# A Mamba-2 layer and a gated MLP with block-quantised weights

A Trainium2 kernel in raw Bass, and a series of changes to it. Each change is traced through the code, then its result is given.

The kernel walks 4096 tokens in `NBLK` = 9 blocks of 512, the first and last of them half empty, and runs the Mamba layer of one block beside the MLP of the block before it. Each engine follows its own step lists: `FIRST` fills the pipeline, `ORDER` is the repeated part, and `LAST` drains it. The PE writes three PSUM banks in rotation for Mamba, three for the MLP's gate and up products, and two for the down product, while the DVE, the scalar engine and the Pool read and write the SBUF tiles. The sync engine loads tokens, stores results and spreads the decay rows over all partitions through a DRAM buffer. Semaphores with running counts, most of them computed by `count`, order the steps, and `bank_read` holds a PE write until the bank's previous content has been read.

## The inputs

The reference program's inputs, by name, type and shape:

~~~text
L0_attn_u: float32 [4, 1024, 256]
L0_attn_in_proj_kernel: float32 [256, 1288]
L0_attn_conv1d_weight: float32 [768, 4]
L0_attn_conv1d_bias: float32 [768]
L0_attn_dt_bias: float32 [8]
L0_attn_A_log: float32 [8]
L0_attn_D: float32 [8]
L0_attn_norm_weight: float32 [512]
L0_attn_out_proj_kernel: float32 [512, 256]
L0_ffn_gate_W_packed: int32 [2048, 128]
L0_ffn_gate_scales: float32 [2048, 8]
L0_ffn_up_W_packed: int32 [2048, 128]
L0_ffn_up_scales: float32 [2048, 8]
L0_ffn_down_W_packed: int32 [256, 1024]
L0_ffn_down_scales: float32 [256, 64]
~~~

## The kernel

This version passes the check below. Parts that the changes do not touch are left out, as marked.

~~~python
from contextlib import ExitStack
import numpy as np
import concourse.bass as bass
from concourse import mybir
ALU = mybir.AluOpType
ACT = mybir.ActivationFunctionType
F32 = mybir.dt.float32
F32R = mybir.dt.float32r
F16 = mybir.dt.float16
BF16 = mybir.dt.bfloat16
I32 = mybir.dt.int32
U8 = mybir.dt.uint8
P = 128
BATCH, SEQ, DM = 4, 1024, 256
HEADS, HD, DI, NSTATE, TAPS = 8, 64, 512, 128, 4
CONV = DI + 2 * NSTATE
ZX = 2 * DI + 2 * NSTATE + HEADS
XBC = DI + HEADS
MLP, SBLK = 2048, 32
EPS = 1e-5
BLK = 512
NBLK = BATCH * SEQ // BLK + 1
SUB = 256
CH = 128
KD = DM // P
KI = DI // P
CT = CONV // P
NT = MLP // P
TT = BLK // P
TINY = 1e-30
LOW_SIGN_HIGH_SIZE = (1 << 12) + (1 << 21)
HIGH_SIGN_LOW_SIZE = (1 << 24) + (1 << 9)
TOP = -(1 << 31)
CODE_SCALE = 2.0 ** 14
PIECE = 512
PIECES = MLP // PIECE
MATS = 3
PASSES = ((0, 0), (0, 1), (1, 0))
MAMBA_BANKS = dict(xt=("xt",), cs=("cs",), ip=("ip",), z=("z",), gb=("gb",),
                   xtr=("xtr",), yo=("yo",), yd=("yd",), st=("st",), yt=("yt",), out=("out",))
FFN_BANKS = dict(x1t=("x1t",), gu=("gate", "up"))
ORDER = {
    "pe": """
        gu:0< cs:0 gu:1< ct:0 gu:2< dn:0< gu:3< dn:1< dn:2< xtr:0 gu:4< gb:0 yo:0 gu:5<
        dn:3< yd:0 st:0 gu:6< yt:0 xtr:1 dn:4< out:0 yo:1 dn:5< yd:1 st:1 xt:1 gu:7< yt:1 ip:3 gu:8< dn:6< out:1
        z:3 z:4 dn:7< ip:4 gu:9< cs:1 ip:5 gu:10< dn:8< z:5 ct:1 gu:11< dn:9< gb:1
        gu:12< dn:10< yo:2 xtr:2 xt:0> gu:13< yd:2 st:2 dn:11< yt:2 dn:12< xtr:3 out:2 yo:3 yd:3 gu:14< st:3
        dn:13< yt:3 gu:15< x1t:0 out:3 z:0> z:1> dn:14< dn:15< ip:0> ip:1> x1t:1 z:2> ip:2>""",
    "act": """
        silu:0 gelu:0< gelu:1< split:0< split:1< gelu:2< silu:1 split:2< gate:2 gelu:3< silu:2 exps:0
        decay_matrix:0 decay_matrix:1 decay_matrix:2 split:3< gelu:4< decay_matrix:3 gb_copy:0 split:4< gelu:5<
        square:0 yt_split:0 split:5< gelu:6< split:6< xn_split:1 square:1 gelu:7< yt_split:1 split:7< taps:3
        gelu:8< split:8< dt_bias:1 gate:3 gate:4 silu:3 taps:4 gelu:9< gelu:10< split:9< taps:5 silu:4 gate:5
        silu:5 split:10< gelu:11< exps:1 split:11< decay_matrix:4 decay_matrix:5 decay_matrix:6 decay_matrix:7
        gb_copy:1 gelu:12< xn_split:0> split:12< gelu:13< yt_split:2 square:2 split:13< gelu:14< square:3
        yt_split:3 gelu:15< split:14< split:15< gate:0> x1_split:0 gate:1> dt_bias:0> taps:0> taps:1> x1_split:1
        taps:2>""",
    "dve": """
        decays:0 inter:0< inter:1< conv:1 inter:2< sums:0 conv:2 decay_sums:0 decay_sums:1 decay_sums:2 inter:3<
        xdt:0 stats1:1 gb_copy:0 decay_sums:3 decayed_products:0 xn:1 inter:4< yoff:0 ydiag:0 decayed_products:1
        state:0 inter:5< yt_split:0 inter:6< xdt:1 stats2:0 yoff:1 ln2:0 ydiag:1 xn_split:1 state:1 inter:7<
        yt_split:1 x1n:0 conv:3 inter:8< stats2:1 dt_bias:1 ln2:1 softplus:1 conv:4 inter:9< decays:1 inter:10<
        stats1:0> conv:5 sums:1 decay_sums:4 decay_sums:5 decay_sums:6 gb_copy:1 xn:0> inter:11< decay_sums:7
        decayed_products:2 decayed_products:3 xdt:2 inter:12< yoff:2 inter:13< xn_split:0> ydiag:2 state:2
        yt_split:2 xdt:3 stats2:2 yoff:3 ln2:2 ydiag:3 state:3 inter:14< x1n:1 yt_split:3 inter:15< x1n:2
        stats2:3 dt_bias:0> ln2:3 fin:0< x1n:3 x1_split:0 conv:0> x1_split:1 softplus:0> ln4:0<""",
    "pool": """
        split:0< split:1< split:2< xdt:0 split:3< stats1:1 yoff:0 split:4< split:5< split:6< stats2:0 xdt:1
        yoff:1 ln2:0 split:7< split:8< stats2:1 split:9< stats1:0> split:10< split:11< xdt:2 ln2:1 yoff:2
        split:12< split:13< xdt:3 stats2:2 yoff:3 ln2:2 split:14< split:15< stats2:3 ln2:3 fin:0<""",
}
FIRST = {
    "pe": """
        xt:1 ip:3 z:3 z:4 ip:4 ip:5 cs:1 z:5 ct:1 gb:1 yo:2 xtr:2 st:2 xt:0> yd:2 yt:2
        xtr:3 out:2 yo:3 yd:3 st:3 yt:3 out:3 z:0> z:1> ip:0> ip:1> x1t:1 ip:2> z:2> cs:0> gu:0 ct:0>         gu:1 gb:0> xtr:0> gu:2 dn:0 gu:3 yo:0> yd:0> st:0> dn:1 dn:2 yt:0> xtr:1> gu:4 gu:5
# ... lines 76 to 85 left out
        silu:0> silu:1> silu:2> exps:0> split:0 decay_sums:0> decay_matrix:0> decay_sums:1> decay_matrix:1>
        gelu:1 split:1 gelu:2 gb_copy:0> split:2 decay_sums:2> decay_matrix:2> decay_sums:3> decay_matrix:3>
        gelu:3 square:0> split:3 yt_split:0> gelu:4 split:4 gelu:5 split:5 xn_split:1> gelu:6 yt_split:1>
        square:1> split:6 gelu:7 split:7 gelu:8 split:8 taps:3> gelu:9 gate:3> gate:4> dt_bias:1> taps:4>
        gelu:10 silu:3> split:9 taps:5> split:10 silu:4> gate:5> silu:5> decay_sums:4> decay_matrix:4>
        decay_sums:5> exps:1> decay_matrix:5> decay_sums:6> decay_matrix:6> decay_sums:7> decay_matrix:7>
        gelu:11 gelu:12 split:11 gb_copy:1> split:12 xn_split:0>> gelu:13 square:2> yt_split:2> split:13 gelu:14
        gelu:15 split:14 yt_split:3> x1_split:0> split:15 square:3> gate:0>> gate:1>> taps:0>> dt_bias:0>>
        x1_split:1> taps:1>> taps:2>>""",
    "dve": """
        stats1:1 xn:1 wi_split:0 wo_split:0 rates:0 dq:0 wo_lo:0 dq:1 scale:0 stats1:0> scale:1 xn:0> dq:2
        xn_split:1 scale:2 dl:1 dq:3 dq:4 scale:3 scale:4 dt_bias:1 dq:5 conv:3 dl:4 scale:5 softplus:1 conv:4
        decays:1 conv:5 sums:1 dq:6 dl:5 dq:7 dq:8 dq:9 dl:3 gb_copy:1 scale:6 decayed_products:2 xdt:2 yoff:2
        dl:2 decayed_products:3 ydiag:2 state:2 xn_split:0> scale:7 dq:10 xdt:3 yt_split:2 dl:0 dq:11 scale:8
        scale:9 yoff:3 stats2:2 ydiag:3 ln2:2 dl:7 yt_split:3 scale:10 state:3 stats2:3 scale:11 dt_bias:0>
        ln2:3 dl:6 x1n:2 x1n:3 conv:0> softplus:0> x1_split:1 conv:1> decays:0> conv:2> sums:0> dl:10 inter:0
        dl:8 dl:11 dl:9 gb_copy:0> inter:1 decayed_products:0> inter:2 xdt:0> yoff:0> ydiag:0> state:0> inter:3
        stats1:1> xdt:1> yt_split:0> xn:1> inter:4 decayed_products:1> inter:5 yoff:1> stats2:0> ydiag:1> ln2:0>
        yt_split:1> inter:6 state:1> xn_split:1> inter:7 inter:8 stats2:1> dt_bias:1> ln2:1> inter:9 conv:3>
        softplus:1> conv:4> inter:10 decays:1> conv:5> sums:1> stats1:0>> gb_copy:1> decayed_products:2> xn:0>>
        decayed_products:3> inter:11 xdt:2> inter:12 yoff:2> xn_split:0>> ydiag:2> state:2> inter:13 x1n:0>
        x1n:1> yt_split:2> inter:14 xdt:3> yoff:3> stats2:2> ydiag:3> ln2:2> yt_split:3> state:3> inter:15
        x1n:2> stats2:3> dt_bias:0>> ln2:3> x1_split:0> x1n:3> conv:0>> fin:0 x1_split:1> softplus:0>> ln4:0""",
    "pool": """
        stats1:1 wi_split:0 stats1:0> xdt:2 yoff:2 xdt:3 yoff:3 stats2:2 ln2:2 stats2:3 ln2:3 split:0 split:1
        xdt:0> split:2 yoff:0> split:3 stats1:1> xdt:1> split:4 yoff:1> split:5 stats2:0> split:6 split:7
        split:8 ln2:0> stats2:1> stats1:0>> split:9 split:10 xdt:2> yoff:2> split:11 split:12 ln2:1> split:13
        xdt:3> yoff:3> stats2:2> ln2:2> split:14 stats2:3> ln2:3> split:15 fin:0""",
}
LAST = {
    "pe": """
        gu:0< gu:1< gu:2< dn:0< gu:3< dn:1< gu:4< dn:2< gu:5< dn:3< gu:6< dn:4< gu:7< dn:5< gu:8< dn:6< gu:9< dn:7< gu:10< dn:8< gu:11< dn:9< gu:12< dn:10< gu:13< dn:11< gu:14< dn:12< gu:15< dn:13< dn:14< dn:15<""",
# ... lines 118 to 124 left out
SUMS_ON_ACT = ((0, 1), (1, 0), (1, 1))
# ... lines 126 to 135 left out
ORDER, FIRST, LAST = parse(ORDER), parse(FIRST), parse(LAST)
PER_HALF = dict(stats1=1, xn=1, xt=1, xn_split=1, dt_bias=1, softplus=1, cs=1,
# ... lines 138 to 141 left out
AWAY = dict(before=-1, this=0, next=1, after=2)
def there(name, k, i):
    if not isinstance(i, int):
        return True
    if name in PER_HALF and (i, k // PER_HALF[name]) in ((0, 0), (NBLK - 1, 1)):
        return False
    return 0 <= i < NBLK
def tiles(f):
    if isinstance(f, int) and f in (0, NBLK - 1):
        return range(TT // 2, TT) if f == 0 else range(TT // 2)
    return range(TT)
def halves(f):
    return slice(tiles(f)[0] // 2, tiles(f)[-1] // 2 + 1)
def columns(f):
    return slice(CH * tiles(f)[0], CH * (tiles(f)[-1] + 1))
def iteration_steps(engine):
    return ORDER[engine]
def bank_uses(banks):
    return [(use, k, whose, name) for name, k, whose in iteration_steps("pe") for use in banks.get(name, ())]
def build(nc, u, in_proj, conv_w, conv_b, dt_bias_in, a_log, d_skip, norm_w, out_proj,
          packed, scales, out):
    ctx = ExitStack()
    with ctx:
        def sb(name, shape, dt=F32, stack=ctx):
            return stack.enter_context(nc.sbuf_tensor(name, shape, dt))
        def sem(name):
            return ctx.enter_context(nc.semaphore(name))
# ... lines 169 to 245 left out
        mb = [ctx.enter_context(nc.psum_tensor(f"mb{b}", [P, 512], F32)) for b in range(3)]
        fb = [ctx.enter_context(nc.psum_tensor(f"fb{b}", [P, 512], F32)) for b in range(3)]
        db = [ctx.enter_context(nc.psum_tensor(f"db{b}", [P, 512], F32)) for b in range(2)]
# ... lines 249 to 281 left out
            var4=1, rstd4=1, d_read=1, outs=2,
            ln1_link=4, dt_link=12, conv_link=30, out_link=24, fin_link=3)
        s = {name: sem("s_" + name) for name in per_block}
        whole = ("gate", "up", "gelu", "inter", "hi", "lo", "down", "var4", "rstd4", "d_read", "fin_link")
        def count(name, i, k):
            absent = 0 if name in whole else per_block[name] // 2
            return i * per_block[name] - absent + (k + 1)
        def wait_before(eng, name, i, k):
            value = count(name, i, k)
            if not isinstance(value, int) or value > 0:
                eng.wait_ge(s[name], value)
        m_uses, f_uses = bank_uses(MAMBA_BANKS), bank_uses(FFN_BANKS)
        read_by = dict(xt="xnt", ip="tap", cs="ct_read", z="sz", gb="gbs",
                       xtr="skip", yo="t1", yd="ydiag", st="state", yt="yts", out="attn",
                       x1t="x1ts", gate="gelu", up="inter")
        m_bank = {use[:2]: mb[n % 3] for n, use in enumerate(m_uses)}
        f_bank = {use[:2]: fb[n % 3] for n, use in enumerate(f_uses)}
        def drive(eng, engine, do, prologue):
            def run(steps, i, par):
                for name, k, whose in steps:
                    away = AWAY[whose]
                    if there(name, k, i + away):
                        do[name](i + away, par if away % 2 == 0 else 1 - par, k)
            prologue()
            run(FIRST[engine], 0, 0)
# ... lines 307 to 309 left out
        rows = nc.dram_tensor("rows", (2, 2 * HEADS, CH), F32, kind="Internal").ap()
        def halves_before(i, j):
            return 2 * i + j - 1
        u_v = u.rearrange("b (h c p) d -> (b h) p c d", c=2, p=P)
        o_v = out.rearrange("b (h c p) d -> (b h) p c d", c=2, p=P)
        def per_head(ap):
            return ap.rearrange("p (h q) -> p h q", h=HEADS)
        def spread_heads(ap):
            return ap.unsqueeze(2).broadcast_to([P, HEADS, HD])
        def weight_piece(mat, part, c0):
            if mat < 2:
                return (wg, wu)[mat][:, part, :, c0:c0 + PIECE].rearrange("p e (g n) -> p e g n", n=DM)
            n0 = 2 * (c0 // DM)
            return wd[:, part, n0:n0 + 2 * PIECE // DM, :].rearrange("p (g e) n -> p e g n", e=2)
# ... lines 324 to 329 left out
        def words(q):
            return flat(q, 0, 0).bitcast(I32)
        def scale_of(q):
            return flat(q, 0, 1)
        def spread_of(q):
            return flat(q, 1, 0).bitcast(I32)
        def piece(q, part):
            return weight_piece(q % MATS, part, q // MATS * PIECE)
# ... lines 338 to 343 left out
        def by_half(ap, f):
            return ap[:, columns(f)].rearrange("p (h t) -> p h t", t=SUB)
        block = ctx.enter_context(nc.Block())
        @block.sync
        def _(sp):
            def load_x(i, j):
                src = u_v[bass.ds(i * 2 + (j - 1), 1)].rearrange("o p c d -> (o p) c d")
                sp.dma_start(xin[:, j, :, :], src).then_inc(x_loaded[j], 16)
            def next_x(i, j):
                if there("ln2", 2 * j + 1, i + 1) and (i, j) != (0, 0):
                    sp.wait_ge(s["attn"], count("attn", i, 2 * j + 1))
                    load_x(i + 1, j)
            def spread_rows(i, j):
                if not there("cs", j, i):
                    return
                n = halves_before(i, j)
                sp.wait_ge(s["cs_read"], count("cs_read", i, j))
                sp.dma_start(rows[n % 2], csr[0:2 * HEADS, :]).then_inc(rows_stored, 16)
                sp.wait_ge(rows_stored, 16 * n + 16)
                for c in range(2):
# ... lines 364 to 366 left out
                    else:
                        sp.wait_ge(s["yd"], count("yd", i, 2 * j + c - 2))
                    sp.dma_start(lmat[:, c, :, :].rearrange("p h l -> p (h l)"),
                                 rows[n % 2, HEADS * c:HEADS * c + HEADS, :].rearrange("h l -> (h l)").partition_broadcast(P)
# ... lines 371 to 375 left out
            for q in range(MATS * PIECES):
# ... lines 377 to 382 left out
                sp.dma_start(scale_of(q), scales[mat, :, c0:c0 + PIECE].unsqueeze(1)
                             .broadcast_to([8, SBLK // 2, PIECE])).then_inc(scales_loaded[q], 16)
            def store(f, par):
                for j in range(tiles(f)[0] // 2, tiles(f)[-1] // 2 + 1):
                    sp.wait_ge(s["outs"], count("outs", f, j))
                    dst = o_v[bass.ds(f * 2 + (j - 1), 1)].rearrange("o p c d -> (o p) c d")
                    sp.dma_start(dst, xb[:, par, 2 * j:2 * j + 2, :]).then_inc(out_stored, 16)
# ... lines 390 to 400 left out
                def link(ins):
                    n[0] += 1
                    ins.then_inc(setup, 1)
                    pool.wait_ge(setup, n[0])
# ... lines 405 to 414 left out
            def wi_split(i, par, _):
                pool.wait_ge(wi_hi, 3)
                pool.tensor_tensor(wi[:, 1, :, 0:DI], wi_raw[:, :, 0:DI], wi[:, 0, :, 0:DI].bitcast(F32),
                                   ALU.subtract).then_inc(wi_z_ready, 1)
            def rstd(name, dst, src, i, k):
                pool.wait_ge(s["var" + name], count("var" + name, i, k))
                pool.tensor_tensor(dst, src, neg_half[:, 0:src.shape[1]], ALU.pow).then_inc(s["rstd" + name], 1)
            def stats1(i, par, j):
                rstd("1", rs1[:], ve1[:], i, j)
            def xdt_(i, par, q):
                pool.wait_ge(s["ex"], count("ex", i, q // 2))
                pool.wait_ge(s["xdt"], count("xdt", i, q))
                pool.tensor_tensor(per_head(xdd[:]), per_head(xdt[:]), spread_heads(ex[:, q // 2, 1, q % 2, :]),
                                   ALU.mult).then_inc(s["xdd"], 1)
# ... lines 429 to 434 left out
            def stats2(i, par, q):
                rstd("2", rs2[:], ve2[:], i, q)
            def ln2(i, par, q):
                rstd("3", rs3[:, q:q + 1], ve3[:], i, q)
            def split(f, par, n):
                pool.wait_ge(s["hi"], count("hi", f, n))
                hs = halves(f)
                pool.tensor_tensor(hl[:, hs, n % 2, 1, :], hid[:, hs, n % 2, :], hl[:, hs, n % 2, 0, :].bitcast(F32),
                                   ALU.subtract).then_inc(s["lo"], 1)
            def fin(f, par, _):
                at = slice(tiles(f)[0], tiles(f)[-1] + 1)
                rstd("4", rs4[:, at], ve4[:, at], f, 0)
            drive(pool, "pool", dict(wi_split=wi_split, stats1=stats1, stats2=stats2, xdt=xdt_, yoff=yoff, ln2=ln2, split=split, fin=fin), consts)
        @block.scalar
        def _(act):
            def wi_split(i, par, _):
                act.wait_ge(wi_loaded[0], 16)
                act.activation(wi[:, 0, :, XBC:], wi_raw[:, :, DI:DI + CONV], ACT.Copy).then_inc(wi_hi, 1)
                act.activation(wi[:, 0, :, DI:XBC], wi_raw[:, :, DI + CONV:], ACT.Copy).then_inc(wi_hi, 1)
            def wi_z(i, par, _):
                act.wait_ge(wi_loaded[1], 16)
                act.activation(wi[:, 0, :, 0:DI], wi_raw[:, :, 0:DI], ACT.Copy).then_inc(wi_hi, 1)
            def rates(i, par, _):
                act.preload_act_table_set("natural_log_exp_and_others")
                act.wait_ge(small_loaded, 96)
                act.activation(a_neg[:], a_neg[:], ACT.Exp).then_inc(a_exp, 1)
            def wo_split(i, par, _):
                act.wait_ge(wo_scaled, 1)
                act.activation(wo[:, 0, :, :], wo_raw[:], ACT.Copy).then_inc(wo_hi, 1)
            def xn_split(i, par, j):
                act.wait_ge(s["xt"], count("xt", i, j))
                act.activation(xnt[:, 0, :, :], m_bank["xt", j][:], ACT.Copy).then_inc(s["xnt_hi"], 1)
# ... lines 467 to 472 left out
            def exps(i, par, j):
                act.wait_ge(s["sums"], count("sums", i, j))
                act.activation(ex[:, j].rearrange("p a c h -> p (a c h)"), ct_[:].rearrange("p a n -> p (a n)"),
                               ACT.Exp).then_inc(s["ex"], 1)
            def decay_sums(i, par, k):
                c, h0 = k // 2 % 2, 4 * (k % 2)
                act.wait_ge(s["sums"], count("sums", i, k // 4))
                for h in range(4):
                    r = HEADS * c + h0 + h
                    last = act.activation(lmat[:, c, h0 + h, :], lmat[:, c, h0 + h, :], ACT.Relu,
                                          bias=ct_[:, 0, r:r + 1], scale=-1.0)
                last.then_inc(s["upto_s"], 1)
# ... lines 485 to 501 left out
            def silu(i, par, k):
                pr = k % 3
                act.wait_ge(s["conv"], count("conv", i, k))
                act.activation(xc[:, 2 * pr:2 * pr + 2, :], xc[:, 2 * pr:2 * pr + 2, :], ACT.Silu).then_inc(s["xc"], 1)
# ... lines 506 to 514 left out
            def gb_copy(i, par, j):
                act.wait_ge(s["gm"], count("gm", i, j))
                act.activation(gb[:, 2:4, :].rearrange("p a l -> p (a l)"), m_bank["gb", j][:, SUB:],
                               ACT.Copy).then_inc(s["gbs"], 1)
            def square(i, par, q):
                act.wait_ge(s["y"], count("y", i, q))
                act.activation(t1[:], yg[:], ACT.Square, accum_out=ssq[:, q:q + 1]).then_inc(s["ssq"], 1)
            def yt_split(i, par, q):
                act.wait_ge(s["yt"], count("yt", i, q))
                act.activation(yt[:, 0, :, :].rearrange("p k t -> p (k t)"), m_bank["yt", q][:],
                               ACT.Copy).then_inc(s["yt_hi"], 1)
# ... lines 526 to 532 left out
            def gelu(f, par, n):
                act.wait_ge(s["gate"], count("gate", f, n))
                wait_before(act, "lo", f, n - 2)
                act.activation(hid[:, halves(f), n % 2, :], by_half(f_bank["gate", n], f),
                               ACT.Gelu_apprx_tanh).then_inc(s["gelu"], 1)
            def split(f, par, n):
                act.wait_ge(s["inter"], count("inter", f, n))
                wait_before(act, "down", f, n - 2)
                act.activation(hl[:, halves(f), n % 2, 0, :], hid[:, halves(f), n % 2, :], ACT.Copy).then_inc(s["hi"], 1)
            def dq(i, par, q):
# ... lines 543 to 545 left out
                act.activation(words(q), code, ACT.Copy, scale=float(HIGH_SIGN_LOW_SIZE),
                               bias=float(TOP)).then_inc(spread_out, 1)
            def dl(i, par, q):
                act.wait_ge(piece_f32, q + 1)
                act.activation(piece(q, 0), product(q), ACT.Copy).then_inc(piece_hi, 1)
# ... lines 551 to 560 left out
        def _(dve):
            def link(name, i, k, ins):
                ins.then_inc(s[name], 1)
                dve.wait_ge(s[name], count(name, i, k))
            def before_aggr(name, i, k, ins):
                link(name, i, k, ins)
                dve.memset(pause[:], 0.0)
            def wi_split(i, par, _):
                dve.wait_ge(wi_hi, 1)
                dve.tensor_tensor(wi[:, 1, :, XBC:], wi_raw[:, :, DI:DI + CONV],
                                  wi[:, 0, :, XBC:].bitcast(F32), ALU.subtract).then_inc(wi_ready, 1)
                dve.wait_ge(wi_hi, 2)
                dve.tensor_tensor(wi[:, 1, :, DI:XBC], wi_raw[:, :, DI + CONV:], wi[:, 0, :, DI:XBC].bitcast(F32),
                                  ALU.subtract).then_inc(wi_ready, 1)
            def rates(i, par, _):
                dve.wait_ge(a_exp, 1)
                dve.tensor_scalar(a_neg[:], a_neg[:], -1.0, None, ALU.mult).then_inc(a_ready, 1)
                dve.wait_ge(a_ready, 1)
                dve.wait_ge(consts_ready, 1)
# ... lines 580 to 585 left out
            def wo_lo(i, par, _):
                dve.wait_ge(wo_hi, 1)
                dve.tensor_tensor(wo[:, 1, :, :], wo_raw[:], wo[:, 0, :, :].bitcast(F32),
                                  ALU.subtract).then_inc(wo_ready, 1)
            def stats1(i, par, j):
                dve.wait_ge(x_loaded[j], i * 16 + 16 * j)
                x = xin[:, j, :, :]
# ... lines 593 to 599 left out
            def xn_(i, par, j):
                x = xin[:, j, :, :]
                dve.wait_ge(s["rstd1"], count("rstd1", i, j))
                wait_before(dve, "xt", i, j - 1)
                for c in range(2):
                    last = dve.tensor_scalar(xn[:, c, :], x[:, c, :], mv1[:, c, 0:1], rs1[:, c:c + 1],
                                             ALU.subtract, ALU.mult)
                last.then_inc(s["xn"], 1)
            def xn_split(i, par, j):
                dve.wait_ge(s["xnt_hi"], count("xnt_hi", i, j))
                dve.tensor_tensor(xnt[:, 1, :, :], m_bank["xt", j][:].rearrange("p (k t) -> p k t", k=KD),
                                  xnt[:, 0, :, :].bitcast(F32), ALU.subtract).then_inc(s["xnt"], 1)
            def dt_bias(i, par, j):
                for c in range(2):
# ... lines 614 to 618 left out
                dve.scalar_tensor_tensor(out=spn[:], in0=spa[:], scalar=-1.0, in1=spa[:], op0=ALU.mult,
                                         op1=ALU.min).then_inc(s["spn"], 1)
            def softplus(i, par, j):
                dve.wait_ge(s["softln"], count("softln", i, j))
                link("dt_link", i, 6 * j + 0, dve.tensor_scalar(spw[:], spe[:], 1.0, 1.0, ALU.add, ALU.subtract))
# ... lines 624 to 629 left out
                link("dt_link", i, 6 * j + 5, dve.scalar_tensor_tensor(out=dt_[:, j, :], in0=spa[:], scalar=0.0, in1=spr[:],
                                                              op0=ALU.max, op1=ALU.add))
                wait_before(dve, "cs", i, j - 1)
                dve.tensor_tensor(da[:, 0:2 * HEADS].rearrange("p (c h) -> p c h", c=2),
                                  dt_[:, j, :].rearrange("p (c h) -> p c h", c=2),
                                  a_neg[:].unsqueeze(1).broadcast_to([P, 2, HEADS]), ALU.mult).then_inc(s["da"], 1)
            def decays(i, par, j):
                dve.wait_ge(s["cs"], count("cs", i, j))
                wait_before(dve, "ct", i, j - 1)
                if halves_before(i, j) > 0:
                    dve.wait_ge(rows_stored, 16 * halves_before(i, j))
                dve.tensor_copy(csr[:], m_bank["cs", j][:, 0:CH]).then_inc(s["cs_read"], 1)
            def sums(i, par, j):
                wait_before(dve, "ex", i, j - 1)
                wait_before(dve, "upto_s", i, 4 * j - 1)
                dve.wait_ge(s["ct"], count("ct", i, j))
                dve.tensor_copy(ct_[:, 0, :], m_bank["cs", j][:, CH:CH + 2 * HEADS]).then_inc(s["ct_read"], 1)
                for c in range(2):
                    dve.wait_ge(rows_spread[c], 16 * halves_before(i, j) + 16)
                dve.tensor_copy(ct_[:, 2, :].rearrange("p (c h) -> p c h", c=2), lmat[:, :, :, CH - 1])
                dve.wait_ge(s["ct_read"], count("ct_read", i, j))
                dve.tensor_tensor(ct_[:, 1, :].rearrange("p (c h) -> p c h", c=2), lmat[:, :, :, CH - 1],
                                  ct_[:, 0, :].rearrange("p (c h) -> p c h", c=2), ALU.subtract).then_inc(s["sums"], 1)
            def decay_sums(i, par, k):
                c, h0 = k // 2 % 2, 4 * (k % 2)
                dve.wait_ge(s["sums"], count("sums", i, k // 4))
                for h in range(4):
                    r = HEADS * c + h0 + h
                    last = dve.tensor_scalar(lmat[:, c, h0 + h, :], lmat[:, c, h0 + h, :],
                                             ct_[:, 0, r:r + 1], 0.0, ALU.subtract, ALU.min)
                last.then_inc(s["upto_s"], 1)
            def gb_copy(i, par, j):
                dve.wait_ge(s["gb"], count("gb", i, j))
                if isinstance(i, int) and i == 0:
                    dve.wait_ge(wi_z_ready, 1)
                dve.tensor_tensor(gb[:, 0:2, :], m_bank["gb", j][:, 0:SUB].rearrange("p (c l) -> p c l", c=2),
                                  upto[:].unsqueeze(1).broadcast_to([P, 2, CH]), ALU.mult).then_inc(s["gm"], 1)
            def conv(i, par, k):
                pr, slot = k % 3, k % 2
                pair = slice(2 * pr, 2 * pr + 2)
                wait_before(dve, "hist", i, k - 2)
                dve.tensor_copy(raw[:, slot, :, 0:TAPS - 1], hist[:, pair, :]).then_inc(s["hin"], 1)
                dve.wait_ge(s["hin"], count("hin", i, k))
                dve.wait_ge(s["tap"], count("tap", i, k))
                at = {}
                for r, tap in enumerate((2, 1, 0)):
                    for e in range(2):
# ... lines 677 to 682 left out
                        at[e] = 5 * k + 2 * r + e
                        ins.then_inc(s["conv_link"] if 2 * r + e < 5 else s["conv"], 1)
                dve.wait_ge(s["conv"], count("conv", i, k))
                if par == 0 and k < 3:
                    last = dve.memset(hist[:, pair, :], 0.0)
                else:
                    last = dve.tensor_copy(hist[:, pair, :], raw[:, slot, :, SUB:SUB + TAPS - 1])
                last.then_inc(s["hist"], 1)
            def decayed_products(i, par, q):
                c = q % 2
                dve.wait_ge(s["lmat"], count("lmat", i, 2 * q + 1))
                dve.wait_ge(s["gm"], count("gm", i, q // 2))
                dve.tensor_tensor(lmat[:, c, :, :], lmat[:, c, :, :],
                                  gb[:, c, :].unsqueeze(1).broadcast_to([P, HEADS, CH]), ALU.mult).then_inc(s["m"], 1)
            def xdt_(i, par, q):
                c = q % 2
                ps = per_head(m_bank["xtr", q][:])
                wait_before(dve, "ssq", i, q - 1)
                dve.wait_ge(s["xtr"], count("xtr", i, q))
                dve.tensor_tensor(per_head(xdt[:]), ps, spread_heads(dt_[:, q // 2, 8 * c:8 * c + 8]), ALU.mult).then_inc(s["xdt"], 1)
                dve.tensor_tensor(per_head(yg[:]), ps, spread_heads(dsk[:]), ALU.mult).then_inc(s["skip"], 1)
            def yoff(i, par, q):
                c = q % 2
                dve.wait_ge(s["ex"], count("ex", i, q // 2))
                dve.wait_ge(s["yo"], count("yo", i, q))
                dve.tensor_tensor(per_head(t1[:]), per_head(m_bank["yo", q][:]), spread_heads(ex[:, q // 2, 0, c, :]),
                                  ALU.mult).then_inc(s["t1"], 1)
            def state_(i, par, q):
                dve.wait_ge(s["decayed"], count("decayed", i, q))
                dve.wait_ge(s["st"], count("st", i, q))
                if par == 0 and q == 1:
                    dve.memset(state[:], 0.0).then_inc(s["state"], 1)
                else:
                    dve.tensor_tensor(state[:], m_bank["st", q][:], state[:], ALU.add).then_inc(s["state"], 1)
            def ydiag(i, par, q):
                dve.wait_ge(s["yskip"], count("yskip", i, q))
                dve.wait_ge(s["yd"], count("yd", i, q))
                dve.tensor_tensor(yg[:], m_bank["yd", q][:], yg[:], ALU.add).then_inc(s["ydiag"], 1)
                dve.wait_ge(s["ydiag"], count("ydiag", i, q))
                dve.wait_ge(s["sz"], count("sz", i, 3 * (q // 2) + 2))
                dve.tensor_tensor(yg[:], yg[:], sz[:, q % 2, :], ALU.mult).then_inc(s["y"], 1)
            def yt_split(i, par, q):
                dve.wait_ge(s["yt_hi"], count("yt_hi", i, q))
                dve.tensor_tensor(yt[:, 1, :, :].rearrange("p k t -> p (k t)"), m_bank["yt", q][:],
                                  yt[:, 0, :, :].rearrange("p k t -> p (k t)").bitcast(F32),
                                  ALU.subtract).then_inc(s["yts"], 1)
            def stats2(i, par, q):
                ps = m_bank["out", q][:, 0:DM]
# ... lines 731 to 737 left out
            def ln2(i, par, q):
# ... lines 739 to 746 left out
                dve.wait_ge(s["attn"], count("attn", i, q))
                dve.tensor_scalar(x, x, mr2[:], None, ALU.subtract).then_inc(s["x1"], 1)
                dve.wait_ge(s["x1"], count("x1", i, q))
                before_aggr("out_link", i, 6 * q + 4, dve.bn_stats(st3[:], x))
                link("out_link", i, 6 * q + 5, dve.bn_aggr(mv3[:, q, :], st3[:]))
                dve.tensor_scalar(ve3[:], mv3[:, q, 1:2], EPS, CODE_SCALE ** -2, ALU.add, ALU.mult).then_inc(s["var3"], 1)
            def x1n_(f, par, t):
                dve.wait_ge(s["rstd3"], count("rstd3", f, t))
                dve.wait_ge(s["x1"], count("x1", f, t))
                wait_before(dve, "x1t", f, t // 2 - 1)
                dve.tensor_scalar(x1n[:, t % 2, :, :], xb[:, par, t, :].rearrange("p (n two) -> p two n", two=2),
                                  mv3[:, t, 0:1], rs3[:, t:t + 1], ALU.subtract, ALU.mult).then_inc(s["x1n"], 1)
            def x1_split(f, par, j):
                dve.wait_ge(s["x1t_hi"], count("x1t_hi", f, j))
                dve.tensor_tensor(x1t[:, j, 1, :, :], f_bank["x1t", j][:].rearrange("p (k t) -> p k t", k=KD),
                                  x1t[:, j, 0, :, :].bitcast(F32), ALU.subtract).then_inc(s["x1ts"], 1)
            def inter(f, par, n):
                dve.wait_ge(s["gelu"], count("gelu", f, n))
                dve.wait_ge(s["up"], count("up", f, n))
                dve.tensor_tensor(hid[:, halves(f), n % 2, :], by_half(f_bank["up", n], f), hid[:, halves(f), n % 2, :],
                                  ALU.mult).then_inc(s["inter"], 1)
            def fin(f, par, _):
                at = slice(tiles(f)[0], tiles(f)[-1] + 1)
# ... lines 770 to 777 left out
            def ln4(f, par, _):
# ... lines 779 to 787 left out
                for t in tiles(f):
                    x = xb[:, par, t, :]
                    last = dve.tensor_scalar(x, x, mr4[:, t:t + 1], None, ALU.subtract)
                    if t % 2:
                        last.then_inc(s["outs"], 1)
            def dq(i, par, q):
                w, spread = words(q), spread_of(q)
                dve.wait_ge(spread_out, 2 * q + 2)
                dve.tensor_scalar(spread, spread, 0x0E008000, TOP, ALU.bitwise_and, ALU.bitwise_or).then_inc(dve_dq, 1)
                dve.wait_ge(dve_dq, q + 1)
                dve.scalar_tensor_tensor(out=w, in0=w, scalar=TOP + 0x0E00, in1=spread, op0=ALU.bitwise_and,
                                         op1=ALU.bitwise_xor).then_inc(codes_ready, 1)
            def scale(i, par, q):
                dve.wait_ge(codes_ready, q + 1)
                dve.wait_ge(scales_loaded[q], 16)
# ... lines 803 to 806 left out
                last.then_inc(piece_f32, 1)
            def dl(i, par, q):
                dve.wait_ge(piece_hi, q + 1)
                dve.tensor_tensor(piece(q, 1), product(q), piece(q, 0).bitcast(F32),
                                  ALU.subtract).then_inc(piece_lo[q], 1)
            drive(dve, "dve", dict(stats1=stats1, xn=xn_, xn_split=xn_split, dt_bias=dt_bias, softplus=softplus, decays=decays, sums=sums, decay_sums=decay_sums,
                            conv=conv, gb_copy=gb_copy,
# ... lines 814 to 817 left out
        def _(pe):
            def bank_read(uses, use, i):
                u = [v[:2] for v in uses].index(use)
                it = i - AWAY[uses[u][2]]
                v, back = u, 0
                while not isinstance(it, int) or it - back >= -1:
                    v -= 3
                    if v < 0:
                        v, back = max(w for w in range(len(uses)) if w % 3 == u % 3), back + 1
                    name, k, whose, step = uses[v]
                    if there(step, k, it - back + AWAY[whose]):
                        pe.wait_ge(s[read_by[name]], count(read_by[name], it - back + AWAY[whose], k))
                        return
            def split_matmul(ps, lhs, rhs, nk, start=True, stop=True, check=False):
                todo = [(a, b, k) for k in range(nk) for a, b in PASSES]
                for n, (a, b, k) in enumerate(todo):
# ... lines 834 to 836 left out
            def piece_read(f, n, mat):
                if isinstance(f, int) and f == 0 and n % (PIECE // P) == 0:
                    q = n // (PIECE // P) * MATS + mat
                    pe.wait_ge(piece_lo[q], 1)
            def identity():
                pe.wait_ge(ident_ready, 1)
            def xt(i, par, j):
                ps = m_bank["xt", j]
                pe.wait_ge(s["xn"], count("xn", i, j))
                bank_read(m_uses, ("xt", j), i)
                for c in range(2):
                    for k in range(KD):
                        last = pe.transpose(ps[:, SUB * k + CH * c:SUB * k + CH * c + CH], xn[:, c, P * k:P * k + P],
                                            ident[:])
                last.then_inc(s["xt"], 1)
            def ip(i, par, q):
                ps = m_bank["ip", q]
                if isinstance(i, int) and i == 0 and q == 3:
                    pe.wait_ge(wi_ready, 2)
                pe.wait_ge(s["xnt"], count("xnt", i, q // 3))
                bank_read(m_uses, ("ip", q), i)
                for e in range(2):
                    c0 = XBC + P * (2 * (q % 3) + e)
                    last = split_matmul(ps[:, SUB * e:SUB * e + SUB], lambda a, k: wi[:, a, k, c0:c0 + P],
                                        lambda b, k: xnt[:, b, k, :], KD)
                last.then_inc(s["ip"], 1)
            def cs(i, par, j):
                ps = m_bank["cs", j]
                if isinstance(i, int) and i == 0:
                    pe.wait_ge(consts_ready, 1)
                pe.wait_ge(s["da"], count("da", i, j))
                bank_read(m_uses, ("cs", j), i)
                pe.matmul(ps[:, 0:CH], da[:], upto[:], start=True, stop=True).then_inc(s["cs"], 1)
            def ct(i, par, j):
                pe.wait_ge(s["cs_read"], count("cs_read", i, j))
                pe.matmul(m_bank["cs", j][:, CH:CH + 2 * HEADS], csr[:], ident[:, 0:2 * HEADS], start=True,
                          stop=True).then_inc(s["ct"], 1)
            def z(i, par, q):
                j, part = q // 3, q % 3
                if isinstance(i, int) and i == 0:
                    pe.wait_ge(wi_ready, 2)
                    pe.wait_ge(wi_z_ready, 1)
                pe.wait_ge(s["xnt"], count("xnt", i, j))
                bank_read(m_uses, ("z", q), i)
                if part < 2:
                    last = split_matmul(m_bank["z", q][:, 0:SUB + HEADS], lambda a, k: xnt[:, a, k, CH * part:CH * part + CH],
                                        lambda b, k: wi[:, b, k, SUB:XBC], KD)
                else:
                    for c in range(2):
                        last = split_matmul(m_bank["z", q][:, SUB * c:SUB * c + SUB],
                                            lambda a, k: xnt[:, a, k, CH * c:CH * c + CH],
                                            lambda b, k: wi[:, b, k, 0:SUB], KD)
                last.then_inc(s["z"], 1)
            def gb_(i, par, j):
# ... lines 891 to 896 left out
                for c in range(2):
                    last = pe.transpose(ps[:, SUB + CH * c:SUB + CH * c + CH], xc[:, 4, CH * c:CH * c + CH], ident[:])
                last.then_inc(s["gb"], 1)
            def xtr(i, par, q):
                c = q % 2
# ... lines 902 to 905 left out
            def yo(i, par, q):
                c = q % 2
                wait_before(pe, "state", i, q - 1)
                bank_read(m_uses, ("yo", q), i)
                pe.matmul(m_bank["yo", q][:], xc[:, 5, CH * c:CH * c + CH], state[:], start=True,
                          stop=True).then_inc(s["yo"], 1)
            def yd(i, par, q):
                c = q % 2
                pe.wait_ge(s["xdt"], count("xdt", i, q))
                pe.wait_ge(s["m"], count("m", i, q))
                bank_read(m_uses, ("yd", q), i)
                for h in range(HEADS):
                    last = pe.matmul(m_bank["yd", q][:, HD * h:HD * h + HD], lmat[:, c, h, :], xdt[:, HD * h:HD * h + HD],
                                     start=True, stop=True)
                last.then_inc(s["yd"], 1)
            def st(i, par, q):
                c = q % 2
                pe.wait_ge(s["xdd"], count("xdd", i, q))
                pe.wait_ge(s["gbs"], count("gbs", i, q // 2))
                bank_read(m_uses, ("st", q), i)
                pe.matmul(m_bank["st", q][:], gb[:, 2 + c, :], xdd[:], start=True, stop=True).then_inc(s["st"], 1)
            def yt_(i, par, q):
                pe.wait_ge(s["y"], count("y", i, q))
                bank_read(m_uses, ("yt", q), i)
                for k in range(KI):
                    last = pe.transpose(m_bank["yt", q][:, CH * k:CH * k + CH], yg[:, P * k:P * k + P], ident[:])
                last.then_inc(s["yt"], 1)
            def out_(i, par, q):
                if isinstance(i, int) and i == 0 and q == 2:
                    pe.wait_ge(wo_ready, 1)
                pe.wait_ge(s["yts"], count("yts", i, q))
                bank_read(m_uses, ("out", q), i)
                split_matmul(m_bank["out", q][:, 0:DM], lambda a, k: yt[:, a, k, :], lambda b, k: wo[:, b, k, :],
# ... lines 939 to 968 left out
def kernel(**inputs):
# ... lines 970 to 974 left out
    def columns(a):
        return a.reshape(8, 128, 2, -1).transpose(3, 0, 2, 1).reshape(a.shape[1], -1)
    def down_words(a):
        return a.T.reshape(8, 128, 256).transpose(1, 0, 2).reshape(128, -1)
    def down_scales(a):
        return a.T.reshape(8, 8, 256).transpose(1, 0, 2).reshape(8, -1)
# ... lines 981 to 995 left out
    args = [nc.dram_tensor(k, v.shape, _mybir.dt.from_np(v.dtype), kind="ExternalInput").ap() for k, v in arrays.items()]
    args.append(nc.dram_tensor("out_0", (BATCH, SEQ, DM), F32, kind="ExternalOutput").ap())
# ... lines 998 to 1001 left out
~~~

## The check

Each version is built for the chip and then run in the instruction-level simulator with its race detector on. The run must end, and the outputs must be finite and agree with the reference within bounds. A version can fail by a data race (a PSUM bank conflict among them), a semaphore race, a deadlock, NaN or inf, wrong values, a read of memory that it has not written, or a refusal by the build. The simulator fills memory that was never written with NaN and refuses most reads of bytes that still belong to an earlier tile.

## Change 1, to the kernel above

~~~diff
--- before.py
+++ after.py
@@ -915,15 +915,18 @@
                 pe.wait_ge(s["m"], count("m", i, q))
                 bank_read(m_uses, ("yd", q), i)
                 for h in range(HEADS):
-                    last = pe.matmul(m_bank["yd", q][:, HD * h:HD * h + HD], lmat[:, c, h, :], xdt[:, HD * h:HD * h + HD],
-                                     start=True, stop=True)
+                    for l0 in range(0, CH, HD):
+                        last = pe.matmul(m_bank["yd", q][l0:l0 + HD, HD * h:HD * h + HD], lmat[:, c, h, l0:l0 + HD],
+                                         xdt[:, HD * h:HD * h + HD], start=True, stop=True)
                 last.then_inc(s["yd"], 1)
             def st(i, par, q):
                 c = q % 2
                 pe.wait_ge(s["xdd"], count("xdd", i, q))
                 pe.wait_ge(s["gbs"], count("gbs", i, q // 2))
                 bank_read(m_uses, ("st", q), i)
-                pe.matmul(m_bank["st", q][:], gb[:, 2 + c, :], xdd[:], start=True, stop=True).then_inc(s["st"], 1)
+                for n0 in range(0, NSTATE, HD):
+                    last = pe.matmul(m_bank["st", q][n0:n0 + HD, :], gb[:, 2 + c, n0:n0 + HD], xdd[:], start=True, stop=True)
+                last.then_inc(s["st"], 1)
             def yt_(i, par, q):
                 pe.wait_ge(s["y"], count("y", i, q))
                 bank_read(m_uses, ("yt", q), i)
~~~

The matmuls of yd and st are each split into two that take 64 stationary columns and write 64 PSUM partitions. Two things are to be checked: whether the operand dtypes of lmat, xdt, gb and xdd admit an output that starts at partition 64, and whether each start=True leaves the results already written in the bank intact until s["yd"] or s["st"] is raised.

Printed DVE and Pool reads of the rounded tiles carry a cast, as in `xnt[:, 0, :, :].bitcast(F32)`, and `split_matmul` combines their two parts. `lmat`, `xdt` and `gb` are read uncast in `decayed_products` and the Pool's `xdt_`, and `yd` and `st` pass them and `xdd` straight to `pe.matmul`: plain F32, one pass. The Trainium skill, "TensorE: Matmul & The Clock Gate", allows an output to start at partition 0, 32, 64 or 96. Columns from `l0` or `n0` therefore land legally on the partitions of the same number.

`yd` issues 8 × 2 = 16 matmuls of 64 partitions by 64 columns, which tile 128 by 512 without overlap; `st` issues 2 of 64 by 512. By the Trainium skill's "PSUM — Partial Sum Buffer", a first matmul clears written bits, not data. Each matmul here contracts all 128 rows at once and none adds later, so cleared bits cost nothing. Matmuls complete in program order, so the one increment on `last` covers them all before `ydiag` or `state_` reads.

Verdict: it passes the check.

Result: the version passed the check.

## Change 2, to the kernel above

~~~diff
--- before.py
+++ after.py
@@ -692,8 +692,9 @@
                 c = q % 2
                 dve.wait_ge(s["lmat"], count("lmat", i, 2 * q + 1))
                 dve.wait_ge(s["gm"], count("gm", i, q // 2))
-                dve.tensor_tensor(lmat[:, c, :, :], lmat[:, c, :, :],
-                                  gb[:, c, :].unsqueeze(1).broadcast_to([P, HEADS, CH]), ALU.mult).then_inc(s["m"], 1)
+                dve.scalar_tensor_tensor(out=lmat[:, c, :, :], in0=lmat[:, c, :, :], scalar=1.0,
+                                         in1=gb[:, c, :].unsqueeze(1).broadcast_to([P, HEADS, CH]), op0=ALU.min,
+                                         op1=ALU.mult).then_inc(s["m"], 1)
             def xdt_(i, par, q):
                 c = q % 2
                 ps = per_head(m_bank["xtr", q][:])
~~~

In decayed_products the tensor_tensor multiply becomes a scalar_tensor_tensor that takes the minimum of lmat and 1.0 before multiplying by gb. Two things are to be checked: whether every lmat value that the product needs is at most 1.0 up to rounding when s["lmat"] is reached, and whether scalar_tensor_tensor accepts the broadcast gb operand with out and in0 the same lmat slice.

`rates` multiplies `a_neg` by -1.0 after `ACT.Exp`, and `dt_` is a softplus, so `da` is never positive and its running sum cannot rise with the token index. `lmat` takes that sum at l minus the sum at s; the DVE caps it with `ALU.min` and 0.0, and the scalar engine applies `ACT.Relu` to the negated difference. At `s["lmat"]`, after the scalar engine's `decay_matrix` (its body is among the lines left out), an entry is the decay between two tokens, the exponential of a number not above zero, so at most 1.0 but for table rounding. Entries with l below s meet the zeros that `upto` put into `gb`. The minimum alters rounding only.

The instruction computes (in0 op0 scalar) op1 in1, as `spn` shows with its negation and minimum. `dq` already writes with `out=w, in0=w`, and here too each element is written where it was read. The `gb` view keeps the shape 128 by 8 by 128 of `lmat`, and both operands start at partition 0, in one quadrant. Both waits stay in front, and `s["m"]` still rises once per q for `yd`.

Verdict: it passes the check.

Result: the version passed the check.

## Change 3, to the kernel above

~~~diff
--- before.py
+++ after.py
@@ -923,7 +923,9 @@
                 pe.wait_ge(s["xdd"], count("xdd", i, q))
                 pe.wait_ge(s["gbs"], count("gbs", i, q // 2))
                 bank_read(m_uses, ("st", q), i)
-                pe.matmul(m_bank["st", q][:], gb[:, 2 + c, :], xdd[:], start=True, stop=True).then_inc(s["st"], 1)
+                for n0 in range(0, NSTATE, HD):
+                    last = pe.matmul(m_bank["st", q][n0:n0 + HD, :], gb[:, 2 + c, n0:n0 + HD], xdd[:], start=True, stop=True)
+                last.then_inc(s["st"], 1)
             def yt_(i, par, q):
                 pe.wait_ge(s["y"], count("y", i, q))
                 bank_read(m_uses, ("yt", q), i)
~~~

The matmul of st is split into two that each take 64 columns of gb and write 64 partitions of the bank, with s["st"] raised by the second. Two things are to be checked: whether gb and xdd have dtypes for which an output starting at partition 64 is legal, and whether the second start=True leaves the first half's results intact for state_.

`gb` is read in `decayed_products` as `gb[:, c, :]`, without the `.bitcast(F32)` that DVE reads of the rounded tiles `wi`, `xnt` and `yt` carry, and `st` multiplies it with `xdd` in a direct `pe.matmul`, not through `split_matmul`. Both are plain F32 operands of a single pass. An output's start partition is its column tile, and for these outputs of 64 partitions 0 and 64 are legal starts, so n0 = 0 and n0 = 64 both fit. Columns `n0:n0 + HD` of `gb` become the output rows of the same numbers, with all 128 contraction rows in each matmul.

The first matmul writes partitions 0 to 63, quadrants 0 and 1; the second writes 64 to 127, quadrants 2 and 3. A `start=True` clears written bits, never data, and only in the quadrants its own matmul writes, so the first half is untouched. Together they fill 128 by 512 fp32 values, the whole bank. Matmuls complete in program order, so the increment on `last` means that both halves are there when `state_` passes `count("st", i, q)`. The count remains one per q.

Verdict: it passes the check.

Result: the version passed the check.
